# A change to a kernel

A Trainium2 kernel in raw Bass for eight cores. Each change is traced through the code before it is run; then its result is given, and at the end why.

## The inputs

The reference program's inputs, by name, type and shape, before any split over the cores:

~~~text
x: float32 [16, 256, 128]
ctx_1024: float32 [16, 64, 128]
mask_BxS2_bf0: bool [16, 64]
mask_BxS2_bk0: bool [16, 64]
g_xattn: float32 [2]
g_ffn: float32 [2]
L0_xattn_Wq: float32 [128, 128]
L0_xattn_bq: float32 [128]
L0_xattn_Wk: float32 [128, 128]
L0_xattn_bk: float32 [128]
L0_xattn_Wv: float32 [128, 128]
L0_xattn_bv: float32 [128]
L0_xattn_Wo: float32 [128, 128]
L0_xattn_bo: float32 [128]
L0_ffn_router_w: float32 [128, 4]
L0_ffn_router_b: float32 [4]
L0_ffn_w1: float32 [4, 128, 512]
L0_ffn_w3: float32 [4, 128, 512]
L0_ffn_w2: float32 [4, 512, 128]
L1_xattn_ln_x_w: float32 [128]
L1_xattn_ln_x_b: float32 [128]
L1_xattn_ln_l_w: float32 [128]
L1_xattn_ln_l_b: float32 [128]
L1_xattn_Wq: float32 [128, 512]
L1_xattn_Wkv: float32 [128, 1024]
L1_xattn_q_scale: float32 [64]
L1_xattn_k_scale: float32 [64]
L1_xattn_Wo: float32 [512, 128]
L1_xattn_ln_o_w: float32 [128]
L1_xattn_ln_o_b: float32 [128]
L1_ffn_Wg: float32 [8, 128]
L1_ffn_routing_bias: float32 [8]
L1_ffn_W1: float32 [8, 341, 128]
L1_ffn_W2: float32 [8, 341, 128]
L1_ffn_W3: float32 [8, 128, 341]
L1_ffn_Ws1: float32 [341, 128]
L1_ffn_Ws2: float32 [341, 128]
L1_ffn_Ws3: float32 [128, 341]
~~~

## The kernel

This version passes the check below. Parts that the changes do not touch are left out, as marked.

~~~python
from contextlib import ExitStack
import concourse.bass as bass
import numpy as np
from concourse import mybir
F32 = mybir.dt.float32
F32R = mybir.dt.float32r
I32 = mybir.dt.int32
U8 = mybir.dt.uint8
ACT = mybir.ActivationFunctionType
ALU = mybir.AluOpType
AX = mybir.AxisListType
P = 128
NCORES = 8
NB, NT, NCTX = 16 // NCORES, 256, 64
TOK, CTX = NB * NT, NB * NCTX
TILES = TOK // P
H0, C0 = 16, 8
H1, C1 = 8, 64
INNER = H1 * C1
KEYS = NT + NCTX
F0, F1 = 512, 341
E0, K0, E1, K1 = 4, 2, 8, 4
QPOS = NT - NCTX
NEG = -float(np.finfo(np.float32).max)
LN_EPS = 1e-5
MAGIC = 0x5F3759DF
COLS = ["bq", "bq_swap", "bk", "bk_swap", "bv", "ln_l_w", "ln_l_b", "ln_x_w", "ln_x_b", "q_scale", "k_scale"]
ROWS = {"bo": P, "bv": P, "router_b": E0, "routing_bias": E1, "ln_o_w": P, "ln_o_b": P, "g": 4}
# ... lines 29 to 32 left out
NROWS = _n
class Layer:
    def __init__(self, name, experts, hidden, routed, top, g):
# ... lines 36 to 40 left out
        self.order += [(e, f) for e in range(experts) for f in range(whole * P, hidden)]
        self.hidden = len(self.order)
        self.units = -(-self.hidden // P)
        self.width = [min(P, self.hidden - u * P) for u in range(self.units)]
        self.pattern, self.patterns = [], []
        for u in range(self.units):
            owners = [self.order[u * P + i][0] for i in range(self.width[u])]
            if self.shared and set(owners) == {0}:
                self.pattern.append(None)
# ... lines 50 to 52 left out
            self.pattern.append(self.patterns.index(owners))
        self.first_unit = [self.pattern.index(p) for p in range(len(self.patterns))]
        self.gated = [u for u in range(self.units) if self.pattern[u] is not None]
    def gated_through(self, u):
        return sum(v <= u for v in self.gated)
    def spreads_at(self, u):
        return [p for p, v in enumerate(self.first_unit) if max(v, GATES_IN + 1) == u]
    @property
    def cols(self):
        return 2 * self.hidden + self.units * P
    def at(self, u):
        return u * 3 * P
    def unit_cols(self, u):
        return 2 * self.width[u] + P
    def high_slot(self, u):
        return u + 1 if u < self.gated[0] else max(u + 1, GATES_IN + 2)
    def down_slot(self, u):
        return u + 3 if u < self.gated[0] else max(u + 3, GATES_IN + 3 + (u - self.gated[0] + 1) // 2)
H_BUFS, HS_BUFS = 6, 4
GATES_IN = 2
L0 = Layer("f0", E0, F0, E0, K0, 2)
L1 = Layer("f1", E1 + 1, F1, E1, K1, 3)
SEL_AT = {L0.name: 0, L1.name: len(L0.patterns) * P}
SEL_COLS = (len(L0.patterns) + len(L1.patterns)) * P
SEL_ROWS = 2 * L1.gates
WA_COLS = 3 * INNER
def pieces(cols, step):
    return [(at, min(step, cols - at)) for at in range(0, cols, step)]
def by_units(L, n):
    return [(L.at(u), sum(L.unit_cols(v) for v in range(u, min(u + n, L.units)))) for u in range(0, L.units, n)]
W0_UNITS, W1_UNITS = 2, 3
W0_PIECES, WA_PIECES, W1_PIECES = by_units(L0, W0_UNITS), pieces(WA_COLS, WA_COLS // 2), by_units(L1, W1_UNITS)
W1_IN_L0 = 8
def constants():
# ... lines 87 to 91 left out
    cos, sin = (np.tile(a, (1, H0)).T.astype(np.float32) for a in (cos, sin))
# ... lines 93 to 99 left out
    tri0, tri1 = (np.tile(np.tril(np.ones((n, n), np.float32), -1).reshape(1, n * n), (P, 1)) for n in (E0, E1))
    sel = np.zeros((SEL_ROWS, SEL_COLS), np.float32)
    for L in (L0, L1):
        for n, owners in enumerate(L.patterns):
            for i, e in enumerate(owners):
# ... lines 105 to 107 left out
CST = {"cos_k": (0, 64), "sin_k": (64, 128), "cos_q": (128, 192), "sin_q": (192, 256),
       "head_of": (256, 260), "vhalf": (260, 276), "barred": (276, 340), "tri0": (340, 356), "tri1": (356, 420)}
NCST = CST["tri1"][1]
def lay_out(a):
# ... lines 112 to 114 left out
    both = lambda v: np.tile(v, P // C1)
# ... lines 116 to 123 left out
    cat9 = lambda shared, w: np.concatenate([shared[None], w])
    def ffn(L, up, gate, down):
        e, h = (np.array(v) for v in zip(*L.order))
        rows = np.zeros((L.units * P, P), np.float32)
        rows[:L.hidden] = down[e, h]
        ups, gates = up[e, :, h].T, gate[e, :, h].T
        return f(*(part for u in range(L.units) for part in (
            ups[:, u * P:u * P + L.width[u]], gates[:, u * P:u * P + L.width[u]], rows[u * P:(u + 1) * P])))
    n1 = lambda n: cat9(a[f"L1_ffn_Ws{n}"], a[f"L1_ffn_W{n}"]).transpose(0, 2, 1)
    return {
# ... lines 134 to 143 left out
        "wo1": np.ascontiguousarray(a["L1_xattn_Wo"].reshape(4, P, P).transpose(1, 0, 2)),
        "w0": ffn(L0, a["L0_ffn_w1"], a["L0_ffn_w3"], a["L0_ffn_w2"]),
        "wa": f(a["L1_xattn_Wq"], a["L1_xattn_Wkv"]),
        "w1": ffn(L1, n1(1), n1(2), n1(3)),
    }
def build(nc, ins, out):
    ctx = ExitStack()
    ds = bass.ds
    with ctx:
        def sb(name, shape, dt=F32, scope=ctx):
            return scope.enter_context(nc.sbuf_tensor(name, shape, dt))
        def sem(name):
            return ctx.enter_context(nc.semaphore(name))
# ... lines 157 to 160 left out
        rows = sb("rows", [P, NROWS])
        cols = sb("cols", [P, len(COLS)])
        rw = sb("rw", [P, E0 + E1])
        rw_r = sb("rw_r", [P, 2 * (E0 + E1)], F32R)
# ... lines 165 to 173 left out
        def split_weights(name, n, scope):
            raw_scope = ExitStack()
            raw = sb(f"{name}_raw", [P, n], scope=raw_scope)
            raw_scope.close()
            return raw, sb(f"{name}_lo", [P, n], F32R, scope=scope), sb(f"{name}_hi", [P, n], F32R, scope=scope)
        wa_raw, wa_lo, wa_hi = split_weights("wa", WA_COLS, ctx)
        w1_raw, w1_lo, w1_hi = split_weights("w1", L1.cols, ctx)
        scope_b = ExitStack()
        xs_hi, xs_lo = (sb(n, [P, TOK], F32R, scope=scope_b) for n in ("xs_hi", "xs_lo"))
        act_t = sb("act_t", [P, 2, TOK], scope=scope_b)
        h32 = sb("h32", [P, H_BUFS, TOK], scope=scope_b)
        h_hi, h_lo = (sb(n, [P, HS_BUFS, TOK], F32R, scope=scope_b) for n in ("h_hi", "h_lo"))
        acc = sb("acc", [P, TOK], scope=scope_b)
        lg, lgd, gex = (sb(n, [P, TILES, E1], scope=scope_b) for n in ("lg", "lgd", "gex"))
        ghot = sb("ghot", [P, TILES, L1.gates], scope=scope_b)
        gred = sb("gred", [P, 3, TILES], scope=scope_b)
        cmp_gt, cmp_eq = (sb(n, [P, TILES, E1 * E1], scope=scope_b) for n in ("cmp_gt", "cmp_eq"))
        g2 = sb("g2", [P, TILES, 2 * L1.gates], F32R, scope=scope_b)
        gT = sb("gT", [2 * L1.gates, TOK], F32R, scope=scope_b)
        w0_raw, w0_lo, w0_hi = split_weights("w0", L0.cols, scope_b)
        scope_b.close()
        scope_a = ExitStack()
# ... lines 196 to 236 left out
        bank = [ctx.enter_context(nc.psum_tensor(f"bank{i}", [P, 512], F32)) for i in range(8)]
        def C(name):
            a, b = CST[name]
            return cst[:, a:b]
        def col(name):
            k = COLS.index(name)
            return cols[:, k:k + 1]
        def row(name):
            a, b = ROW_AT[name]
            return rows[:, a:b]
        def wide(ap, n):
            return ap.unsqueeze(1).to_broadcast([P, n, ap.shape[1]])
        ctx_loaded, xq_loaded, xr_loaded, small_loaded, late_loaded, sel_loaded, stored = (sem(n) for n in (
            "ctx_loaded", "xq_loaded", "xr_loaded", "small_loaded", "late_loaded", "sel_loaded", "stored"))
        w0_loaded = [sem(f"w0_loaded_{i}") for i in range(len(W0_PIECES))]
        wa_loaded = [sem(f"wa_loaded_{i}") for i in range(len(WA_PIECES))]
        w1_loaded = [sem(f"w1_loaded_{i}") for i in range(len(W1_PIECES))]
        w0_hi_made, wa_hi_made, w1_hi_made = sem("w0_hi_made"), sem("wa_hi_made"), sem("w1_hi_made")
        w0_lo_made, wa_lo_made, w1_lo_made = (sem(n) for n in ("w0_lo_made", "wa_lo_made", "w1_lo_made"))
# ... lines 256 to 271 left out
        class FfnSems:
            def __init__(self, L):
                self.rows, self.turned, self.x_hi, self.x_lo, self.logits, self.shifted, self.gate_exp, self.gates, \
                    self.gates_turned, self.gT, self.up, self.silu, self.h, self.gated, self.hi, self.lo, self.down, \
                    self.spread, self.y_read, self.y_turned, self.x = (sem(f"{L.name}_{n}") for n in (
                        "rows", "turned", "x_hi", "x_lo", "logits", "shifted", "gate_exp", "gates", "gates_turned",
                        "gT", "up", "silu", "h", "gated", "hi", "lo", "down", "spread", "y_read",
                        "y_turned", "x"))
        S_OF = {L0.name: FfnSems(L0), L1.name: FfnSems(L1)}
        A_BANKS, B_BANKS, Y_BANK, X_BANK = (0, 1), (2, 3, 6), 4, 7
        G_BANKS = (5, X_BANK)
        START = [("p", "q", 0), ("p", "q", 1), ("p", "k", 0), ("p", "k", 1), ("tq", 0, 0), ("tq", 0, 2),
                 ("p", "v", 0), ("p", "v", 1), ("p", "k", 2), ("p", "k", 3), ("tc", 0, 0), ("tk", 0, 0), ("tk", 0, 2)]
        RAMP = [("p", "q", 2), ("p", "q", 3)]
        BESIDE_SLOT = {0: ([], [("tq", 1, 0), ("tq", 1, 2)]),
                       1: ([("p", "v", 2), ("p", "v", 3)], [("tk", 1, 0), ("tk", 1, 2)]),
                       4: ([], [("o", 0, 0)])}
        END = [("o", 1, 0)]
        WORK = START + RAMP + [w for both in BESIDE_SLOT.values() for part in both for w in part] + END
        QK_TILES = [w for w in WORK if w[0] == "p" and w[1] != "v"]
        V_TILES = [w for w in WORK if w[0] == "p" and w[1] == "v"]
        TQ, TK = [w for w in WORK if w[0] == "tq"], [w for w in WORK if w[0] in ("tc", "tk")]
        TURNS = [w for w in WORK if w[0] in ("tq", "tc", "tk")]
        PROJECTED = [w for w in WORK if w[0] == "p"]
        def read_of(w):
            if w[0] == "p":
                return (c_v, V_TILES.index(w) + 1) if w[1] == "v" else (c_sq, QK_TILES.index(w) + 1)
            if w[0] == "o":
                return c_yd, w[1] + 1
            return (c_tq, TQ.index(w) + 1) if w[0] == "tq" else (c_tk, TK.index(w) + 1)
        def bank_of(w):
            return bank[5 + WORK.index(w) % 2]
        def sum_at(kind, t):
            return 1 + 4 * (t // 2) + 2 * (kind == "k") + t % 2
        SLOTS = NB * 4
        AHEAD = 2
        PT_BANKS = (2, 3, 7)
        MIDDLE_BY_ACT = SLOTS - 2
        def beside(m):
            return BESIDE_SLOT.get(m, ([], []))
        block = ctx.enter_context(nc.Block())
        @block.sync
        def _(sp):
            rows_x = ins["x"].rearrange("(b t p) d -> p t b d", p=P, t=2)
            tiles_x = x[:, :, :].rearrange("p (b t) d -> p t b d", t=2)
            sp.dma_start(tiles_x[:, 1], rows_x[:, 1]).then_inc(xq_loaded, 16)
            sp.dma_start(ctxr[:, :], ins["ctx"]).then_inc(ctx_loaded, 16)
            for dst, name in ((ctxT[:, :], "ctxT"), (eye[:, :], "eye"), (wA[:, :, :], "wA"), (cols[:, :], "cols"),
                              (rows[:, :], "rows"), (cst[:, :], "cst"), (pad[:, :], "pad")):
                sp.dma_start(dst, ins[name]).then_inc(small_loaded, 16)
            sp.dma_start(tiles_x[:, 0], rows_x[:, 0]).then_inc(xr_loaded, 16)
            for n, (at, width) in enumerate(W0_PIECES):
                sp.dma_start(w0_raw[:, at:at + width], ins["w0"][:, at:at + width]).then_inc(w0_loaded[n], 16)
            for dst, name in ((kmask[:, :, :], "kmask"), (rw[:, :], "rw"), (wo1[:, :, :], "wo1")):
                sp.dma_start(dst, ins[name]).then_inc(late_loaded, 16)
            for n, (at, width) in enumerate(WA_PIECES):
                sp.dma_start(wa_raw[:, at:at + width], ins["wa"][:, at:at + width]).then_inc(wa_loaded[n], 16)
            for n, (at, width) in enumerate(W1_PIECES):
                sp.dma_start(w1_raw[:, at:at + width], ins["w1"][:, at:at + width]).then_inc(w1_loaded[n], 16)
            rows_out = out.rearrange("(t p) d -> p t d", p=P)
            for b in range(NB):
                sp.wait_ge(S_OF[L1.name].x, b + 1)
                sp.dma_start(rows_out[:, 2 * b:2 * b + 2, :], x[:, 2 * b:2 * b + 2, :]).then_inc(stored, 16)
            sp.wait_ge(stored, 16 * NB)
        SMALL, LATE = 7 * 16, 3 * 16
        @block.gpsimd
        def _(pool):
            def lo_part(raw, hi, lo, at, width):
                return pool.tensor_tensor(lo[:, at:at + width], raw[:, at:at + width],
                                          hi[:, at:at + width].bitcast(F32), ALU.subtract)
            def w1_lo_part(u):
                pool.wait_ge(w1_hi_made, u + 1)
                lo_part(w1_raw, w1_hi, w1_lo, L1.at(u), L1.unit_cols(u)).then_inc(w1_lo_made, 1)
            def h_low(L, u):
                S, w = S_OF[L.name], L.width[u]
                if u >= HS_BUFS:
                    pool.wait_ge(S.down, u - HS_BUFS + 1)
                pool.wait_ge(S.hi, u + 1)
                pool.tensor_tensor(h_lo[0:w, u % HS_BUFS, :], h32[0:w, u % H_BUFS, :],
                                   h_hi[0:w, u % HS_BUFS, :].bitcast(F32), ALU.subtract).then_inc(S.lo, 1)
            def p_normed(m, t):
                pool.wait_ge(c_rd, 2 * m + t + 1)
                for it in (2 * t, 2 * t + 1):
                    p = sc[:, m % 3, it, :]
                    ins_ = pool.tensor_tensor(p, p, smalls[m % 3][:, 3, it:it + 1].to_broadcast([P, KEYS]), ALU.mult)
                ins_.then_inc(c_pn, 1)
            pool.dma_start(sel[:, :], ins["sel"]).then_inc(sel_loaded, 16)
            for n, piece in enumerate(W0_PIECES):
                pool.wait_ge(w0_hi_made, n + 1)
                lo_part(w0_raw, w0_hi, w0_lo, *piece).then_inc(w0_lo_made, 1)
            for n, piece in enumerate(WA_PIECES):
                pool.wait_ge(wa_hi_made, n + 1)
                lo_part(wa_raw, wa_hi, wa_lo, *piece).then_inc(wa_lo_made, 1)
            for u in range(L0.units):
                h_low(L0, u)
                if u % 2:
                    w1_lo_part(u // 2)
            rest = list(range(W1_IN_L0, L1.units))
            pool.wait_ge(c_rq, 1)
            keys = kc32[:, :].rearrange("p (h c) -> p h c", h=H1)
            pool.tensor_tensor(keys, keys, rqb[:, 1, 0:H1].unsqueeze(2).to_broadcast([P, H1, C1]), ALU.mult)\
                .then_inc(c_kcn, 1)
            for m in range(SLOTS):
                for t in range(2):
                    p_normed(m, t)
                for n in rest[m::SLOTS]:
                    w1_lo_part(n)
            for u in range(L1.units):
                h_low(L1, u)
        @block.tensor
        def _(pe):
            def keep_clock_up(n):
                for _ in range(n):
                    pe.matmul(bank[0][:, :], eye[:, :], wo1[:, :, :].rearrange("p a b -> p (a b)"), start=True, stop=True)
            def pass_a():
                pe.wait_ge(small_loaded, SMALL)
                pe.matmul(bank[1][:, 0:CTX], wA[:, 2, :], ctxT[:, :], start=True, stop=True)
                pe.matmul(bank[1][:, CTX:2 * CTX], wA[:, 3, :], ctxT[:, :], start=True, stop=True).then_inc(a_k, 1)
                pe.wait_ge(a_ctxdup, 1)
                for b in range(NB):
                    mm = pe.matmul(bank[2][:, b * P:(b + 1) * P], ctxdup[:, b, :, :].rearrange("p a b -> p (a b)"),
                                   wA[:, 4, :], start=True, stop=True)
                mm.then_inc(a_vp, 1)
                pe.wait_ge(a_xq, 1)
                for b in range(NB):
                    mm = pe.transpose(bank[0][:, b * P:(b + 1) * P], xn[:, 2 * b + 1, :], eye[:, :])
                mm.then_inc(a_t, 1)
                pe.wait_ge(a_xqT, 1)
                qin = xqT[:, :, :].rearrange("p a b -> p (a b)")
                pe.matmul(bank[0][:, 256:384], wA[:, 0, :], qin, start=True, stop=True)
                pe.matmul(bank[0][:, 384:512], wA[:, 1, :], qin, start=True, stop=True).then_inc(a_qp, 1)
                pe.wait_ge(a_kdone, 1)
                pe.matmul(bank[5][:, 0:NB], wA[:, 4, :], mctx[:, :], start=True, stop=True).then_inc(a_k, 1)
                pe.wait_ge(c_cn, 1)
                pe.transpose(bank[6][:, 0:CTX], ctxr[:, :], eye[:, :]).then_inc(c_ct, 1)
                pe.wait_ge(a_q, 1)
                for g in range(4):
                    for b in range(NB):
                        mm = pe.matmul(bank[1 + g][64 * b:64 * b + 64, 0:256], qT[32 * g:32 * g + 32, b, :],
                                       kbd[32 * g:32 * g + 32, b, :, :].rearrange("p a b -> p (a b)"),
                                       start=True, stop=True)
                    mm.then_inc(a_s, 1)
                pe.wait_ge(a_om, 1)
                for b in range(NB):
                    mm = pe.matmul(bank[0][:, b * P:(b + 1) * P], om_rows[:, b, :], wA[:, 5, :], start=True, stop=True)
                mm.then_inc(a_early, 1)
                for g in range(4):
                    pe.wait_ge(a_exp, g + 1)
                    if g == 0:
                        pe.wait_ge(c_c32, 1)
                        pe.wait_ge(a_om, 1)
                    for h in (2 * g, 2 * g + 1):
                        mm = pe.transpose(bank[5 + h // 4][:, (h % 4) * P:(h % 4 + 1) * P],
                                          pr[:, 2 * h:2 * h + 2, :].rearrange("p a b -> p (a b)"), eye[:, :])
                    if g % 2:
                        mm.then_inc(a_pt, 1)
                pe.wait_ge(a_kb, 1)
                for h in range(8):
                    if h % 4 == 0:
                        pe.wait_ge(a_pT, h // 4 + 1)
                    for b in range(NB):
                        mm = pe.matmul(bank[7][64 * b:64 * b + 64, 16 * h:16 * h + 16], pT[:, h, 64 * b:64 * b + 64],
                                       vbd[:, b, h, :], start=True, stop=True)
                mm.then_inc(a_pv, 1)
                pe.wait_ge(a_on, 1)
                pe.transpose(bank[7][:, P:2 * P], on[:, :], eye[:, :]).then_inc(a_ot, 1)
                pe.wait_ge(a_oT, 1)
                for b in range(NB):
                    mm = pe.matmul(bank[5][:, b * P:(b + 1) * P], oT[:, b, :], wA[:, 5, :], start=True, stop=True)
                mm.then_inc(a_y, 1)
            def c_context():
                pe.wait_ge(wa_lo_made, len(WA_PIECES))
                for to, w0 in ((bank[1], INNER), (bank[2], 2 * INNER)):
                    for q, (xt, wt) in enumerate(((ctx_hi, wa_hi), (ctx_hi, wa_lo), (ctx_lo, wa_hi))):
                        mm = pe.matmul(to[:, :], xt[:, :], wt[:, w0:w0 + INNER], start=(q == 0), stop=(q == 2))
                    mm.then_inc(c_kvc, 1)
            def ffn(L, w_hi, w_lo, split_done):
                S, G = S_OF[L.name], L.gates
                def logits():
                    pe.wait_ge(S.x_lo, 1)
                    r0 = 0 if L is L0 else 2 * E0
                    for t in range(TILES):
                        o, part = t * 2 * L.E, slice(t * P, (t + 1) * P)
                        pe.matmul(bank[X_BANK][:, o:o + 2 * L.E], xs_hi[:, part], rw_r[:, r0:r0 + 2 * L.E],
                                  start=True, stop=False, skip_group_check=True)
                        mm = pe.matmul(bank[X_BANK][:, o:o + L.E], xs_lo[:, part], rw_r[:, r0:r0 + L.E],
                                       start=False, stop=True, skip_group_check=True)
                    mm.then_inc(S.logits, 1)
                def up(u):
                    w = L.width[u]
                    if u >= len(A_BANKS):
                        pe.wait_ge(S.silu, u - len(A_BANKS) + 1)
                    if u >= len(B_BANKS):
                        pe.wait_ge(S.h, u - len(B_BANKS) + 1)
                    split_done(u)
                    a, b = (bank[A_BANKS[u % 2]], L.at(u)), (bank[B_BANKS[u % 3]], L.at(u) + w)
# ... lines 468 to 475 left out
                    mm.then_inc(S.up, 1)
                def down(u):
                    w, at = L.width[u], L.at(u) + 2 * L.width[u]
                    pe.wait_ge(S.hi, u + 1)
                    for q, (wt, ht) in enumerate(((w_hi, h_hi), (w_lo, h_hi), (w_hi, h_lo))):
                        if q == 2:
                            pe.wait_ge(S.lo, u + 1)
                        mm = pe.matmul(bank[Y_BANK][:, :], wt[0:w, at:at + P], ht[0:w, u % HS_BUFS, :],
                                       start=(u == 0 and q == 0), stop=(u == L.units - 1 and q == 2))
                    mm.then_inc(S.down, 1)
                pe.wait_ge(S.rows, 1)
                for t in range(TILES):
                    mm = pe.transpose(bank[X_BANK][:, t * P:(t + 1) * P], xn[:, t, :], eye[:, :])
                mm.then_inc(S.turned, 1)
                pe.wait_ge(S.x_hi, 1)
                for u in range(L.units):
                    up(u)
                    if u == GATES_IN:
# ... lines 494 to 497 left out
                        mm.then_inc(S.gates_turned, 1)
                    for v in range(L.units):
                        if L.down_slot(v) == u:
                            down(v)
                    for p in L.spreads_at(u):
                        pe.wait_ge(S.gT, 1)
                        if p >= len(G_BANKS):
                            last = max(v for v in L.gated if L.pattern[v] == p - len(G_BANKS))
                            pe.wait_ge(S.gated, L.gated_through(last))
                        at = SEL_AT[L.name] + p * P
                        pe.matmul(bank[G_BANKS[p % 2]][:, :], sel[0:2 * G, at:at + P], gT[0:2 * G, :], start=True,
                                  stop=True).then_inc(S.spread, 1)
                for v in range(L.units):
                    if L.down_slot(v) >= L.units:
                        down(v)
                pe.wait_ge(S.y_read, 1)
                for t in range(TILES):
                    mm = pe.transpose(bank[X_BANK][:, t * P:(t + 1) * P], acc[:, t * P:(t + 1) * P], eye[:, :])
                mm.then_inc(S.y_turned, 1)
            def c_work(w):
# ... lines 518 to 520 left out
                if w[0] == "p":
                    _, kind, t = w
                    w0 = {"q": 0, "k": INNER, "v": 2 * INNER}[kind]
                    hi, lo = kv_hi[:, t * P:(t + 1) * P], kv_lo[:, t * P:(t + 1) * P]
                    for q, (xt, wt) in enumerate(((hi, wa_hi), (hi, wa_lo), (lo, wa_hi))):
                        if n == 0 and q == 2:
                            pe.wait_ge(c_lo, 1)
# ... lines 528 to 554 left out
            def c_scores(m, t):
                b, g = divmod(m, 4)
                pe.wait_ge(c_tq, TQ.index(("tq", b, g // 2 * 2)) + 1)
                pe.wait_ge(c_tk, TK.index(("tk", b, g // 2 * 2)) + 1)
                if m + t > 0:
                    pe.wait_ge(c_sm, 4 * m + 2 * t)
                for half in range(2):
                    part = slice(64 * half, 64 * half + 64)
                    pe.matmul(bank[half][:, 0:KEYS], qcT[part, b, g, t * P:(t + 1) * P], kcT[part, b, g, :],
                              start=True, stop=True).then_inc(c_s, 1)
# ... lines 565 to 593 left out
            def pass_c():
# ... lines 595 to 604 left out
                for t in range(2):
                    c_work(RAMP[t])
                    c_scores(1, t)
                for m in range(SLOTS):
                    first, second = beside(m)
                    for w in first:
                        c_work(w)
                    if m + AHEAD < SLOTS:
                        c_scores(m + AHEAD, 0)
                    for kt in range(3):
                        c_turn_p(m, kt)
                    for w in second:
                        c_work(w)
                    if m + AHEAD < SLOTS:
                        c_scores(m + AHEAD, 1)
                    c_values(m)
# ... lines 621 to 626 left out
            pe.wait_ge(sel_loaded, 16)
            ffn(L0, w0_hi, w0_lo, lambda u: pe.wait_ge(w0_lo_made, u // W0_UNITS + 1))
            c_context()
            keep_clock_up(3)
            pass_c()
            pe.wait_ge(c_yd, NB)
            keep_clock_up(4)
            ffn(L1, w1_hi, w1_lo, lambda u: pe.wait_ge(w1_lo_made, u + 1))
        @block.scalar
        def _(act):
            def hi_part(raw, hi, at, width):
                return act.copy(hi[:, at:at + width], raw[:, at:at + width])
            def w0_hi_part(n):
                act.wait_ge(w0_loaded[n], 16)
                hi_part(w0_raw, w0_hi, *W0_PIECES[n]).then_inc(w0_hi_made, 1)
            def w1_hi_part(u):
                act.wait_ge(w1_loaded[u // W1_UNITS], 16)
                hi_part(w1_raw, w1_hi, L1.at(u), L1.unit_cols(u)).then_inc(w1_hi_made, 1)
            def pass_a():
                act.wait_ge(small_loaded, SMALL)
# ... lines 647 to 657 left out
                act.copy(ctx_hi[:, :], ctx32[:, :]).then_inc(c_chi, 1)
                for n in range(len(W0_PIECES) - 1):
                    w0_hi_part(n)
                for g in range(4):
                    part = slice(4 * g, 4 * g + 4)
                    act.wait_ge(a_sm, g + 1)
                    act.activation(pr[:, part, :], sm[:, part, :], ACT.Exp).then_inc(a_exp, 1)
                w0_hi_part(len(W0_PIECES) - 1)
                for k in range(2):
                    act.wait_ge(a_pt, k + 1)
# ... lines 668 to 677 left out
            def c_context_in():
                act.wait_ge(c_kvc, 1)
                act.copy(kc32[:, :], bank[1][:, :])
                act.activation(sq[:, 1, :], bank[1][:, :], ACT.Square).then_inc(c_csq, 1)
                act.wait_ge(c_kvc, 2)
                act.copy(vc32[:, :], bank[2][:, :]).then_inc(c_vc, 1)
            def ffn(L):
                S, E, G = S_OF[L.name], L.E, L.gates
                def silu(u):
                    w = L.width[u]
                    act.wait_ge(S.up, u + 1)
                    if u >= 2:
                        act.wait_ge(S.h, u - 1)
                    act.activation(act_t[0:w, u % 2, :], bank[A_BANKS[u % 2]][0:w, :], ACT.Silu).then_inc(S.silu, 1)
                def h_high(u):
                    w = L.width[u]
                    act.wait_ge(S.h, u + 1)
                    if L.pattern[u] is not None:
                        act.wait_ge(S.gated, L.gated_through(u))
                    if u >= HS_BUFS:
                        act.wait_ge(S.down, u - HS_BUFS + 1)
                    act.copy(h_hi[0:w, u % HS_BUFS, :], h32[0:w, u % H_BUFS, :]).then_inc(S.hi, 1)
                act.wait_ge(S.turned, 1)
                act.copy(xs_hi[:, :], bank[X_BANK][:, :]).then_inc(S.x_hi, 1)
                act.wait_ge(S.shifted, 1)
                act.activation(gex[:, :, 0:E], lgd[:, :, 0:E], ACT.Exp).then_inc(S.gate_exp, 1)
                for u in range(L.units):
                    silu(u)
                    if u == GATES_IN:
                        act.wait_ge(S.gates_turned, 1)
                        act.copy(gT[0:2 * G, :], bank[X_BANK][0:2 * G, :]).then_inc(S.gT, 1)
                    for v in range(L.units):
                        if L.high_slot(v) == u:
                            h_high(v)
                    if L is L0:
                        for v in (2 * u - 2, 2 * u - 1):
                            if 0 <= v < L1.units:
                                w1_hi_part(v)
                for v in range(L.units):
                    if L.high_slot(v) >= L.units:
                        h_high(v)
                if L is L0:
                    act.activation(warm[:, :], tg[:, 0:1], ACT.Exp)
                act.wait_ge(S.down, L.units)
                act.copy(acc[:, :], bank[Y_BANK][:, :]).then_inc(S.y_read, 1)
            def c_inputs():
                act.wait_ge(c_t, 1)
                for to, done in ((kv_hi, c_hi), (lat32, c_lat32)):
                    act.activation(to[:, :], bank[7][:, :], ACT.Identity, scale=col("ln_l_w"),
                                   bias=col("ln_l_b")).then_inc(done, 1)
# ... lines 728 to 756 left out
            def c_exps(m, t):
                b, g = divmod(m, 4)
                small = smalls[m % 3]
                act.wait_ge(c_nb, 2 * m + t + 1)
                for it in (2 * t, 2 * t + 1):
                    s_ = sc[:, m % 3, it, :]
                    at = (1 + 4 * b + t) * H1 + 2 * g + it % 2
                    ins_ = act.activation(s_, s_, ACT.Exp, scale=rqb[:, 1, at:at + 1], bias=small[:, 1, it:it + 1],
                                          accum_out=small[:, 2, it:it + 1])
                ins_.then_inc(c_exp, 1)
            def c_p_in(m):
                b = m // 4
                if m >= 2:
                    act.wait_ge(c_pv, m - 1)
                act.wait_ge(c_pt, 3 * m + 1)
                act.copy(pcT[:, m % 2, 0, :], bank[PT_BANKS[0]][:, :]).then_inc(c_p0, 1)
                if m >= MIDDLE_BY_ACT:
                    act.wait_ge(c_pt, 3 * m + 2)
                    act.copy(pcT[:, m % 2, 1, :], bank[PT_BANKS[1]][:, :]).then_inc(c_p1, 1)
                act.wait_ge(c_pt, 3 * m + 3)
                part = slice(NCTX * b, NCTX * (b + 1))
                act.copy(pcT[part, m % 2, 2, :], bank[PT_BANKS[2]][part, :]).then_inc(c_p2, 1)
            def c_o_in(m):
                b, g = divmod(m, 4)
                act.wait_ge(c_pv, m + 1)
                act.copy(ocT[:, b, g, :], bank[4][:, 0:NT]).then_inc(c_o, 1)
            def pass_c():
# ... lines 784 to 790 left out
                for t in range(2):
                    c_work(RAMP[t])
                    c_exps(1, t)
                for m in range(SLOTS):
                    first, second = beside(m)
                    for w in first:
                        c_work(w)
                    c_p_in(m)
                    if m + AHEAD < SLOTS:
                        c_exps(m + AHEAD, 0)
                    for w in second:
                        c_work(w)
                    if m + AHEAD < SLOTS:
                        c_exps(m + AHEAD, 1)
                    c_o_in(m)
            pass_a()
            ffn(L0)
            pass_c()
            ffn(L1)
        @block.vector
        def _(dve):
            done = [0]
            def link(ins_):
                done[0] += 1
                ins_.then_inc(own, 1)
                dve.wait_ge(own, done[0])
# ... lines 817 to 832 left out
            def tile(t):
                return x[:, t, :]
            def row_stats(tiles):
                for t in tiles:
                    ins_ = dve.bn_stats(stat[:, t, :], tile(t))
                link(ins_)
                for t in tiles:
                    ins_ = dve.bn_aggr(mv[:, t, :], stat[:, t, :])
                link(ins_)
            def rows_in(tiles, mul=1.0, add=LN_EPS):
                some = range(TILES)[tiles]
                r = rsqrt(mv[:, tiles, 1], len(some), mul, add)
                for i, t in enumerate(some):
                    ins_ = dve.tensor_scalar(xn[:, t, :], tile(t), mv[:, t, 0:1], r[:, i:i + 1], ALU.subtract, ALU.mult)
                return ins_
            def a_add(product, t):
                xs = x[:, :, :].rearrange("p (b t) d -> p t b d", t=2)[:, t]
                link(dve.tensor_tensor(ytmp[:, :, :], product.rearrange("p (b d) -> p b d", b=NB), wide(row("bo"), NB),
                                       ALU.add))
                return dve.scalar_tensor_tensor(out=xs, in0=ytmp[:, :, :], scalar=tg[:, 0:1], in1=xs,
                                                op0=ALU.mult, op1=ALU.add)
            def pass_a():
# ... lines 855 to 863 left out
                for b in range(NB):
                    t = 2 * b + 1
                    ins_ = dve.tensor_scalar(xn[:, t, :], tile(t), mv[:, t, 0:1], r[:, t - 1:t], ALU.subtract, ALU.mult)
                ins_.then_inc(a_xq, 1)
                dve.tensor_scalar(ctxr[:, :], ctxr[:, :], mv[:, 2, 0:1], r[:, 1:2], ALU.subtract, ALU.mult)\
                   .then_inc(c_cn, 1)
                dve.wait_ge(small_loaded, SMALL)
# ... lines 871 to 900 left out
                for g in range(4):
# ... lines 902 to 906 left out
                    dve.tensor_tensor(sm[:, part, :], sm[:, part, :],
                                      sred[:, 0, part].unsqueeze(2).to_broadcast([P, 4, NCTX]), ALU.subtract)\
                       .then_inc(a_sm, 1)
                dve.wait_ge(gate_ready, 1)
# ... lines 911 to 917 left out
                dve.wait_ge(c_chi, 1)
                dve.tensor_tensor(ctx_lo[:, :], ctx32[:, :], ctx_hi[:, :].bitcast(F32), ALU.subtract).then_inc(c_clo, 1)
                dve.wait_ge(a_pv, 1)
                dve.tensor_tensor(on[:, :].rearrange("p (h c) -> p h c", h=H0),
# ... lines 922 to 927 left out
                for r0, c0, n in ((0, 0, E0), (2 * E0, E0, E1)):
                    ins_ = dve.tensor_tensor(rw_r[:, r0 + n:r0 + 2 * n], rw[:, c0:c0 + n],
                                             rw_r[:, r0:r0 + n].bitcast(F32), ALU.subtract)
                ins_.then_inc(rw_ready, 1)
                rows_in(slice(0, TILES, 2))
                dve.wait_ge(a_y, 1)
                link(a_add(bank[5][:, 0:256], 1))
                row_stats((1, 3))
            def ffn(L):
                S, E, G, sh = S_OF[L.name], L.E, L.gates, L.shared
                hot = ghot[:, :, sh:sh + E]
                def route():
                    dve.wait_ge(S.logits, 1)
                    two = bank[X_BANK][:, 0:2 * TILES * E].rearrange("p (t e) -> p t e", t=TILES)
                    l, d = lg[:, :, 0:E], lgd[:, :, 0:E]
                    bias, tri = ("router_b", "tri0") if L is L0 else ("routing_bias", "tri1")
                    link(dve.tensor_tensor(l, two[:, :, E:2 * E], wide(row(bias), TILES), ALU.add))
                    link(dve.tensor_tensor(l, two[:, :, 0:E], l, ALU.add))
                    link(dve.tensor_reduce(gred[:, 0, :], l, AX.X, ALU.max))
                    dve.tensor_tensor(d, l, gred[:, 0, :].unsqueeze(2).to_broadcast([P, TILES, E]), ALU.subtract)\
                       .then_inc(S.shifted, 1)
                    flat_gt, flat_eq = cmp_gt[:, :, 0:E * E], cmp_eq[:, :, 0:E * E]
                    gt, eq = (a.rearrange("p t (a b) -> p t a b", a=E) for a in (flat_gt, flat_eq))
                    other = l.unsqueeze(2).to_broadcast([P, TILES, E, E])
                    mine = l.unsqueeze(3).to_broadcast([P, TILES, E, E])
                    dve.tensor_tensor(gt, other, mine, ALU.is_gt)
                    link(dve.tensor_tensor(eq, other, mine, ALU.is_equal))
                    link(dve.tensor_tensor(flat_eq, flat_eq, wide(C(tri), TILES), ALU.mult))
                    link(dve.tensor_tensor(gt, gt, eq, ALU.add))
                    link(dve.tensor_reduce(hot, gt, AX.X, ALU.add))
                    link(dve.tensor_scalar(hot, hot, float(L.K), None, ALU.is_lt))
                    dve.wait_ge(S.gate_exp, 1)
                    link(dve.tensor_tensor(hot, hot, gex[:, :, 0:E], ALU.mult))
                    link(dve.tensor_reduce(gred[:, 1, :], hot, AX.X, ALU.add))
                    link(dve.reciprocal(gred[:, 2, :], gred[:, 1, :]))
                    link(dve.tensor_scalar(gred[:, 2, :], gred[:, 2, :], tg[:, L.g:L.g + 1], None, ALU.mult))
                    if sh:
                        dve.tensor_copy(ghot[:, :, 0:1], tg[:, L.g:L.g + 1].unsqueeze(1).to_broadcast([P, TILES, 1]))
                    link(dve.tensor_tensor(hot, hot, gred[:, 2, :].unsqueeze(2).to_broadcast([P, TILES, E]), ALU.mult))
                    link(dve.tensor_copy(g2[:, :, 0:G], ghot[:, :, 0:G]))
                    dve.tensor_tensor(g2[:, :, G:2 * G], ghot[:, :, 0:G], g2[:, :, 0:G].bitcast(F32), ALU.subtract)\
                       .then_inc(S.gates, 1)
                def hidden(u):
                    w = L.width[u]
                    a, b = act_t[0:w, u % 2, :], bank[B_BANKS[u % 3]][0:w, :]
                    dve.wait_ge(S.silu, u + 1)
                    if u >= H_BUFS:
                        dve.wait_ge(S.lo, u - H_BUFS + 1)
                    h = h32[0:w, u % H_BUFS, :]
                    if L.pattern[u] is None:
                        ins_ = dve.scalar_tensor_tensor(out=h, in0=a, scalar=tg[0:w, L.g:L.g + 1], in1=b,
                                                        op0=ALU.mult, op1=ALU.mult)
                    else:
                        ins_ = dve.tensor_tensor(h, a, b, ALU.mult)
                    ins_.then_inc(S.h, 1)
                def gate(u):
                    w, p = L.width[u], L.pattern[u]
                    if p is None:
                        return
                    h = h32[0:w, u % H_BUFS, :]
                    dve.wait_ge(S.spread, p + 1)
                    dve.wait_ge(S.h, u + 1)
                    dve.tensor_tensor(h, h, bank[G_BANKS[p % 2]][0:w, :], ALU.mult).then_inc(S.gated, 1)
                rows_in(slice(1, TILES, 2) if L is L0 else slice(2, TILES)).then_inc(S.rows, 1)
                dve.wait_ge(S.x_hi, 1)
                dve.tensor_tensor(xs_lo[:, :], bank[X_BANK][:, :], xs_hi[:, :].bitcast(F32), ALU.subtract)\
                   .then_inc(S.x_lo, 1)
                route()
                for u in range(L.units):
                    hidden(u)
                    for v in range(L.units):
                        if max(v, GATES_IN + 1) == u:
                            gate(v)
                dve.wait_ge(S.y_turned, 1)
                for b in range(NB):
                    xs = x[:, 2 * b:2 * b + 2, :]
                    y = bank[X_BANK][:, b * NT:(b + 1) * NT].rearrange("p (t d) -> p t d", t=2)
                    dve.tensor_tensor(xs, y, xs, ALU.add).then_inc(S.x, 1)
            def c_setup_all():
                for b in range(NB):
                    dve.memset(key_row[:, b, 0:NT], 0.0)
                    dve.tensor_scalar(key_row[:, b, NT:KEYS], kmask[:, b, :], 1.0, -NEG / 2, ALU.subtract, ALU.mult)
                for k, name in enumerate(("ln_o_w", "ln_o_b")):
                    dve.tensor_scalar(lno[:, k, :], row(name), tg[:, 1:2], None, ALU.mult)
                link(dve.tensor_scalar(qks[:, :], col("q_scale"), col("k_scale"), float(C1 ** 0.5), ALU.mult, ALU.mult))
                dve.engine_nop().then_inc(c_setup, 1)
            def c_sum(n, source):
                dve.tensor_reduce(ss[:, n, :], source.rearrange("p (h c) -> p h c", h=H1), AX.X, ALU.add)\
                   .then_inc(c_ss, 1)
            def c_work(w):
                if w[0] == "p" and w[1] != "v":
                    n = QK_TILES.index(w)
                    dve.wait_ge(c_sq, n + 1)
                    c_sum(sum_at(w[1], w[2]), sq[:, n % 2, :])
            def scaled(keys, n):
                inv = rqb[:, 1, n * H1:(n + 1) * H1].unsqueeze(2).to_broadcast([P, H1, C1])
                k3 = keys.rearrange("p (h c) -> p h c", h=H1)
                return dve.tensor_tensor(k3, k3, inv, ALU.mult)
            def c_norms(b):
                n0, n1 = (0, 5) if b == 0 else (5, 9)
                dve.wait_ge(c_ss, 5 if b == 0 else 9)
                rsqrt(ss[:, n0:n1, :].rearrange("p j h -> p (j h)"), (n1 - n0) * H1, least=1e-24, buf=rqb, at=n0 * H1)
                dve.engine_nop().then_inc(c_rq, 1)
                dve.wait_ge(c_qk, QK_TILES.index(("p", "k", 2 * b + 1)) + 1)
                for t in (2 * b, 2 * b + 1):
                    ins_ = scaled(k32[:, t, :], sum_at("k", t))
                ins_.then_inc(c_kn, 1)
            def c_masked(m, t):
                b, g = divmod(m, 4)
                small = smalls[m % 3]
                if m >= 3:
                    dve.wait_ge(c_pt, 3 * (m - 2))
                for half in range(2):
                    it = 2 * t + half
                    dve.wait_ge(c_s, 4 * m + it + 1)
                    dve.tensor_tensor_reduce(sc[:, m % 3, it, :], bank[half][:, 0:KEYS], key_row[:, b, :], 1.0, NEG,
                                             ALU.add, ALU.max, small[:, 0, it:it + 1]).then_inc(c_sm, 1)
                dve.wait_ge(c_sm, 4 * m + 2 * t + 2)
                r = rqb[:, 1, :].rearrange("p (j h) -> p j h", h=H1)[:, 1 + 4 * b + t, 2 * g:2 * g + 2]
                dve.scalar_tensor_tensor(out=small[:, 1, 2 * t:2 * t + 2], in0=small[:, 0, 2 * t:2 * t + 2],
                                         scalar=-1.0, in1=r, op0=ALU.mult, op1=ALU.mult).then_inc(c_nb, 1)
            def c_reciprocals(m, t):
                small = smalls[m % 3]
                part = slice(2 * t, 2 * t + 2)
                dve.wait_ge(c_exp, 2 * m + t + 1)
                dve.reciprocal(small[:, 3, part], small[:, 2, part]).then_inc(c_rd, 1)
            def c_p_in(m):
                if m >= 2:
                    dve.wait_ge(c_pv, m - 1)
                dve.wait_ge(c_pt, 3 * m + 2)
                dve.tensor_copy(pcT[:, m % 2, 1, :], bank[PT_BANKS[1]][:, :]).then_inc(c_p1, 1)
            def c_y_stats(b):
                y = bank_of(("o", b, 0))
                xs = x[:, 2 * b:2 * b + 2, :]
# ... lines 1062 to 1069 left out
                for t in range(2):
                    ins_ = dve.scalar_tensor_tensor(out=yn[:, t, :], in0=y[:, t * P:(t + 1) * P],
                                                    scalar=c_mv[:, t, 0:1], in1=lno[:, 0, :],
                                                    op0=ALU.subtract, op1=ALU.mult)
                ins_.then_inc(c_yd, 1)
            def c_add(b):
                r = rsqrt(c_mv[:, :, 1], 2)
                dve.wait_ge(c_yd, b + 1)
                for t in range(2):
                    ins_ = dve.scalar_tensor_tensor(out=tile(2 * b + t), in0=yn[:, t, :], scalar=r[:, t:t + 1],
                                                    in1=tile(2 * b + t), op0=ALU.mult, op1=ALU.add)
                link(ins_)
                row_stats((2 * b, 2 * b + 1))
            def pass_c():
                dve.wait_ge(S_OF[L0.name].x, NB)
                row_stats(range(TILES))
                rows_in(slice(0, TILES), 1.0 + LN_EPS, LN_EPS * LN_EPS).then_inc(c_xn, 1)
# ... lines 1087 to 1089 left out
                dve.wait_ge(c_lat32, 1)
                dve.tensor_tensor(kv_lo[:, :], lat32[:, :], kv_hi[:, :].bitcast(F32), ALU.subtract).then_inc(c_lo, 1)
                for w in START[:4]:
                    c_work(w)
# ... lines 1094 to 1105 left out
                c_reciprocals(1, 1)
                for m in range(SLOTS):
                    first, second = beside(m)
                    for w in first:
                        c_work(w)
                    if m + AHEAD < SLOTS:
                        c_masked(m + AHEAD, 0)
                    if m < MIDDLE_BY_ACT:
                        c_p_in(m)
                    for w in second:
                        c_work(w)
                    if m + AHEAD < SLOTS:
                        c_masked(m + AHEAD, 1)
                        c_reciprocals(m + AHEAD, 0)
                    if m == 0:
                        c_norms(1)
                    if m + AHEAD < SLOTS:
                        c_reciprocals(m + AHEAD, 1)
                    if m == SLOTS - 3:
                        c_y_stats(0)
                    if m == SLOTS - 2:
                        c_add(0)
                rows_in(slice(0, 2))
                c_y_stats(1)
                c_add(1)
            pass_a()
            ffn(L0)
            pass_c()
            ffn(L1)
PER_CORE = ("x", "ctx_1024", "mask_BxS2_bf0", "mask_BxS2_bk0")
def kernel(**inputs):
# ... lines 1137 to 1142 left out
    ins = {k: nc.dram_tensor(f"in_{k}", a.shape, mybir.dt.from_np(a.dtype), kind="ExternalInput").ap()
           for k, a in arrays[0].items()}
    out = nc.dram_tensor("out_x", (TOK, P), F32, kind="ExternalOutput").ap()
# ... lines 1146 to 1149 left out
~~~

## The check

Each version is built for the chip and then run in the instruction-level simulator with its race detector on. The run must end, and the outputs must be finite and agree with the reference within bounds. A version can fail by a data race, a semaphore race, a deadlock, NaN or inf, wrong values, a read of memory that it has not written, or a refusal by the build. The simulator fills memory that was never written with NaN and refuses most reads of bytes that still belong to an earlier tile.

## Change 1, to the kernel above

~~~diff
--- before.py
+++ after.py
@@ -342,13 +342,6 @@
             def w1_lo_part(u):
                 pool.wait_ge(w1_hi_made, u + 1)
                 lo_part(w1_raw, w1_hi, w1_lo, L1.at(u), L1.unit_cols(u)).then_inc(w1_lo_made, 1)
-            def h_low(L, u):
-                S, w = S_OF[L.name], L.width[u]
-                if u >= HS_BUFS:
-                    pool.wait_ge(S.down, u - HS_BUFS + 1)
-                pool.wait_ge(S.hi, u + 1)
-                pool.tensor_tensor(h_lo[0:w, u % HS_BUFS, :], h32[0:w, u % H_BUFS, :],
-                                   h_hi[0:w, u % HS_BUFS, :].bitcast(F32), ALU.subtract).then_inc(S.lo, 1)
             def p_normed(m, t):
                 pool.wait_ge(c_rd, 2 * m + t + 1)
                 for it in (2 * t, 2 * t + 1):
@@ -363,7 +356,7 @@
                 pool.wait_ge(wa_hi_made, n + 1)
                 lo_part(wa_raw, wa_hi, wa_lo, *piece).then_inc(wa_lo_made, 1)
             for u in range(L0.units):
-                h_low(L0, u)
+                pool.wait_ge(S_OF[L0.name].h, u + 1)
                 if u % 2:
                     w1_lo_part(u // 2)
             rest = list(range(W1_IN_L0, L1.units))
@@ -374,10 +367,8 @@
             for m in range(SLOTS):
                 for t in range(2):
                     p_normed(m, t)
-                for n in rest[m::SLOTS]:
-                    w1_lo_part(n)
-            for u in range(L1.units):
-                h_low(L1, u)
+                for u in rest[m * len(rest) // SLOTS:(m + 1) * len(rest) // SLOTS]:
+                    w1_lo_part(u)
         @block.tensor
         def _(pe):
             def keep_clock_up(n):
@@ -988,6 +979,13 @@
                     dve.wait_ge(S.spread, p + 1)
                     dve.wait_ge(S.h, u + 1)
                     dve.tensor_tensor(h, h, bank[G_BANKS[p % 2]][0:w, :], ALU.mult).then_inc(S.gated, 1)
+                def h_low(u):
+                    w = L.width[u]
+                    if u >= HS_BUFS:
+                        dve.wait_ge(S.down, u - HS_BUFS + 1)
+                    dve.wait_ge(S.hi, u + 1)
+                    dve.tensor_tensor(h_lo[0:w, u % HS_BUFS, :], h32[0:w, u % H_BUFS, :],
+                                      h_hi[0:w, u % HS_BUFS, :].bitcast(F32), ALU.subtract).then_inc(S.lo, 1)
                 rows_in(slice(1, TILES, 2) if L is L0 else slice(2, TILES)).then_inc(S.rows, 1)
                 dve.wait_ge(S.x_hi, 1)
                 dve.tensor_tensor(xs_lo[:, :], bank[X_BANK][:, :], xs_hi[:, :].bitcast(F32), ALU.subtract)\
@@ -998,6 +996,12 @@
                     for v in range(L.units):
                         if max(v, GATES_IN + 1) == u:
                             gate(v)
+                    for v in range(L.units):
+                        if L.high_slot(v) + 1 == u:
+                            h_low(v)
+                for v in range(L.units):
+                    if L.high_slot(v) + 1 >= L.units:
+                        h_low(v)
                 dve.wait_ge(S.y_turned, 1)
                 for b in range(NB):
                     xs = x[:, 2 * b:2 * b + 2, :]
~~~

### Trace

1. The diff, hunk by hunk.
- Pool loses `h_low(L, u)`, with its waits on `S.down` and `S.hi`, its write of `h_lo` and its increment of `S.lo`.
- Pool's L0 loop now runs `pool.wait_ge(S_OF[L0.name].h, u + 1)` in place of `h_low(L0, u)`. `w1_lo_part(u // 2)` stays.
- Pool's pass C loop takes contiguous chunks of `rest` instead of `rest[m::SLOTS]`. The L1 `h_low` loop is removed.
- Vector gains `h_low(u)` with the same operands: `h32`, `h_hi`, `h_lo`, and `S.down`, `S.hi`, `S.lo`.
- Vector's ffn loop calls `h_low(v)` at `L.high_slot(v) + 1 == u`, and a tail loop calls the rest.

2. Shapes. L0 has 4·512/128 = 16 units, none shared, so `gated[0]` is 0. L1 has 9·341 = 3069 hidden rows, so 24 units, the last of width 125. Part of `__init__` is left out; the order of whole units by expert is inferred from the bank reuse, since `spreads_at` with two G banks needs early patterns to finish before later ones.

3. Is each `h_low` called once? In L0 `high_slot(v)` is max(v+1, 4), so calls fall at u = 5 for v = 0..3, u = 6 for v = 4, and u = v+2 onward to v = 13 at u = 15. The tail condition `>= L.units` takes v = 14 and 15. In L1, assuming units 0 and 1 are shared, the slots are 2, 3, 5, 5, 6, then v+2; v = 21 falls at u = 23 and the tail takes 22 and 23. In both layers v ascends, so `S.lo` counts stand for units in order.

4. Can Vector now block itself at `dve.wait_ge(S.lo, u - H_BUFS + 1)`? In L0, `hidden(6)` needs lo 1, and `h_low(0)` was issued at u = 5. `hidden(7)` needs 2, issued at u = 5. `hidden(10)` needs 5, from `h_low(4)` at u = 6. `hidden(15)` needs 10, from `h_low(9)` at u = 11. In L1 `hidden(6)` needs lo 1, issued at u = 2. The increment always stands earlier on the same queue.

5. L0 start, cycle with Tensor and Scalar. Tensor's slot 5 is `up(5)`, then `down(0)`, since `down_slot(0)` = max(3, 5). `down(0)` waits lo 1. Vector reaches `h_low(0)` after `hidden(5)` and `gate(5)`. `hidden(5)` needs silu 6, and Scalar's `silu(5)` precedes `h_high(4)`, which is the one that waits down 1. `silu(5)` needs `up(5)`, which Tensor issues before `down(0)`. `gate(5)` needs spread 2, issued in Tensor's slot 4, before any down. The hi counts 1 to 4 come in Scalar's slot 4. The chain runs forward only.

6. L0, next trips. Tensor's slot 6 has `down(1)` and `down(2)`, needing lo 3, all from Vector's u = 5. Slot 7 has `down(3)` and `down(4)`, needing lo 5: `h_low(4)` at Vector u = 6 needs down 1 (slot 5), hi 5 (Scalar slot 5 after down 1) and `hidden(6)`, fed by `up(6)` in slot 6. Slot 8 has `down(5)` before spread 3 for unit 8; it needs lo 6, from Vector u = 7, which precedes `gate(8)` at u = 8. The spread's wait on gated 4 is met at Vector u = 3.

7. L0, middle and end. `h_low(v)` at Vector u = v+2 needs `down(v-4)`, in Tensor slot v-1, and hi v+1, in Scalar slot v+1. `down(v)` itself is in slot v+3, after `up(v+3)`, whose h wait is v+1. For v = 15: `down(11)` is in slot 14, Scalar's tail does `h_high(15)`, Vector's tail does `h_low(15)`, then Tensor's tail finishes `down(15)`. Vector waits `S.y_turned` only afterwards.

8. L1, where early slots are tighter. Vector u = 2 runs `h_low(0)` and needs hi 1 from Scalar slot 1. Tensor slot 3 runs `down(0)`, needing lo 1, before the first spread; `gate(2)` at Vector u = 3 needs that spread, and `h_low(0)` is already past. Slot 4 runs `down(1)`, needing lo 2 from Vector u = 3, before the spread of unit 4, gated at Vector u = 4. For a unit u in 18..23 the spread follows `down(u-3)`, which needs `h_low(u-3)` at Vector u-1, one trip before `gate(u)`. Could `gate(u-1)` hold that call? For u in 19..23 its spread follows `down(u-4)`, whose low part is at Vector u-2; for u = 18 it stands in slot 16, after `down(13)`, whose low part is at Vector u = 15. The order recedes and never loops.

9. Data hazards on the moved instruction. `h32` is multiplied in place by `gate` on the same engine, and the Trainium skill's VectorE page warns that DRAIN does not make a read-after-write safe. Here `h_low` waits `S.hi`, and `h_high` waits `S.gated` for gated units and `S.h` for others, so the write has completed. `h_hi` reuse: `h_high(v)` waits down v-3, and `down(v-4)` waited lo v-3 before its third product, so the read of `h_hi` is finished. `h_lo` reuse has its own `S.down` wait. `hidden` overwriting `h32` waits `S.lo`, a completion count, even though it is the same engine.

10. Legality. Both inputs lie in SBUF and start at partition 0, so the two-quadrant hang on that skill page does not apply. The F32R output of a Vector subtract has the same form as `xs_lo`. No PSUM operand occurs.

11. Pool's lost waits. Does anything rely on Pool having followed `S.hi` or `S.down`? Its L0 work touches `w1_raw`, `w1_hi`, `w1_lo`, allocated in `ctx`, and `w1_lo_part` keeps its wait on `w1_hi_made`; Scalar makes units 0..7 by slot 4. The next Pool write waits `c_rq`, which Vector raises in pass C, after `dve.wait_ge(S_OF[L0.name].x, NB)`. The new wait on `S.h` is met by `hidden` alone, 16 times.

12. Overlaid scopes. L1's first `h_lo` write formerly stood behind `p_normed` on Pool's queue, ordered after it by its own wait on `S.hi`. Vector's write likewise follows hi 1, hence Scalar's whole pass C, `S.up` and Tensor's pass C. The lines in `c_turn_p` that wait `c_pn` are left out, but Tensor transposes `sc`, which Pool normalises, and the existing `h32` and `h_hi` writes need the same order.

13. `rest` has 16 units, 8..23; chunks are [0:2], [2:4], …, [14:16], each once. `w1_lo_made` now counts units in order, so Tensor's wait u+1 names the right unit exactly. Nothing in pass C waits on it.

14. Weighing. No cycle, unordered access or illegal operand came out of the steps. The riskiest new access is Vector's read of `h32` and `h_hi` in `h_low`, closed by `dve.wait_ge(S.hi, u + 1)`; the riskiest order is `down` ahead of a spread that a gate awaits, closed by the slot arithmetic of step 8. The forecast is a pass, with the left-out `c_turn_p` and unit order as remaining doubt.

Verdict before the run: it passes the check (chance of passing: 90 in 100).

### Result

The version passed the check. It also gave the right result on a Trainium2 chip.

## Why change 1 passed

A near version failed with a data race:

~~~text
RaceCondition: Single-core race (core 0)
READ(w1_lo) without proper synchronization with prior op WRITE(w1_lo) which is Pool instruction #72, but this READ is only synchronized with Pool instructions through #71.
Prior Instruction I-222 :  PL TensorTensor wait:S[w1_hi_made]>=16 out=[dt.float32r@w1_lo_set+5760:[[9210, 128], [1, 384]]] in=[dt.float32@w1_raw_set+5760:[[9210, 128], [1, 384]], dt.float32@w1_hi_set+5760:[[9210, 128], [1, 384]]] op=AluOpType.subtract  update:S[w1_lo_made]++1
[cut]
~~~

From that version to this one:

~~~diff
--- before.py
+++ after.py
@@ -368,6 +368,6 @@
                 for t in range(2):
                     p_normed(m, t)
-                for n in rest[m::SLOTS]:
-                    w1_lo_part(n)
+                for u in rest[m * len(rest) // SLOTS:(m + 1) * len(rest) // SLOTS]:
+                    w1_lo_part(u)
         @block.tensor
         def _(pe):
~~~

The easiest place to break was the count that Tensor waits on in L1: `lambda u: pe.wait_ge(w1_lo_made, u + 1)`. It names unit u only if Pool makes the units in ascending order. `rest[m * len(rest) // SLOTS:(m + 1) * len(rest) // SLOTS]` gives 8, 9, then 10, 11, and so on to 22, 23, so unit 15 is the 16th increment.

The near version kept `rest[m::SLOTS]`, whose order is 8, 16, 9, 17 to 15, 23. The 16th increment is then unit 19, and unit 15 is the 23rd. The message agrees: offset 5760 is 15 × 384, and the write waits `w1_hi_made` >= 16. The reader is cut, but is likely the `up(15)` matmul. Pool #71 is likely the last `p_normed`, known to Tensor through pass C; unit 15 comes just after it.

In the kernel before the change the same stride was safe: Pool's L1 `h_low` followed every `w1_lo_part` in program order, and `down(0)` waits `S.lo` in slot 3, long before `up(15)`. Moving `h_low` to Vector removed that cover. The rule, that a count names a unit only in that order, comes from the code, confirmed by the message.

The trace in hindsight. The forecast was right. Step 13 decided it: "`w1_lo_made` now counts units in order, so Tensor's wait u+1 names the right unit exactly", with chunks [0:2] to [14:16] recounted as 16 units, 8 to 23. The code corrects two details that the result did not turn on. Step 11 puts `w1_raw` in `ctx`, while `split_weights` takes it from `raw_scope` and closes that scope at once. Step 7's slot v-1 for `down(v-4)` holds only from v = 8, since `down_slot` gives 6, 6 and 7 for units 1, 2 and 3. Step 11 asked what relied on Pool's lost waits but did not name Pool's `S.lo`, through which the old stride had been ordered; step 14 ranked the `h32` read as riskiest, though the near version broke at `w1_lo`. The pass settles, for the simulator, the slot cycles of steps 5 to 8, and the chip gave the right result. Step 2's order of units rested on an inference about left-out lines, and step 12 on the left-out `c_turn_p`.

To carry over. When work moves off a queue, list which waits other engines had on its increments there, and check whether they also ordered earlier work on that queue. Where a wait of u + 1 stands for unit u, check that the producer makes the units in ascending order.
